# Two graph message-passing layers with residual layer normalization

A Trainium2 kernel in raw Bass, and a series of changes to it. Each change is traced through the code, then its result is given.

The kernel keeps features transposed and works on 8 blocks of 512 nodes, each engine running its own program ordered by counting semaphores. A first phase forms `x0` from `x`, `W1` and `W2`: the tensor engine fills `hw_ps`, the vector engine sums half of each block over k, and the scalar engine and Pool produce the other half through `prods`. The main loop then multiplies 64 row tiles of the adjacency into `acc_ps`, adds bias, relu and residual into `y`, and normalizes it through `centre`, `square`, `variance`, `inverse_root` and `scale_row`. The 64 column tiles in the `wt` ring are turned into weights by the vector and scalar engines and, twelve steps behind the row tiles, multiplied with `msg`, then added into `sumT`, which is normalized and stored. SBUF and PSUM of the first phase are released when its `first` stacks close and are taken again by main-loop buffers.

## The reference

~~~python
import numpy as np
import jax
import jax.numpy as jnp
def _softmax(x, axis=-1):
    return jax.nn.softmax(x, axis=axis)
def _gelu(x):
    return jax.nn.gelu(x, approximate=True)
def _silu(x):
    return jax.nn.silu(x)
def _sigmoid(x):
    return jax.nn.sigmoid(x)
def _layernorm(x, axis=-1, eps=1e-05):
    m = jnp.mean(x, axis=axis, keepdims=True)
    v = jnp.var(x, axis=axis, keepdims=True)
    return (x - m) / jnp.sqrt(v + eps)
def _scatter_add(tgt, idx, src, axis=0):
    return tgt.at[idx].add(src)
def _segment_sum(src, seg, n):
    return jax.ops.segment_sum(src, seg, n)
kernel_name = 'mk_adj_resnorm_d2_adj_r2_c0c3eb'
def setup_inputs(seed: int=0):
    np.random.seed(seed)
    _w = jnp.asarray
    def _rec_inputs():
        import jax
        import jax.numpy as jnp
        _gk = jax.random.key(seed)
        x = -8.776e-05 + 1 * jax.random.normal(jax.random.fold_in(_gk, 1), (4096, 128), jnp.float32)
        _a = jax.random.bernoulli(jax.random.fold_in(_gk, 2), 0.000976562, (4096, 4096))
        _a = jnp.logical_or(_a, jnp.eye(4096, dtype=bool))
        _af = _a.astype(jnp.float32)
        _af = _af * jax.random.uniform(jax.random.fold_in(_gk, 3), (4096, 4096), jnp.float32, 0.05, 1)
        adj = _af
        return (x, adj)
    x, adj = _rec_inputs()
    def _L0_gnn_setup():
        import jax, jax.numpy as jnp
        import numpy as np
        N = 10000
        D = 128
        F = 128
        K = F // 8
        key = jax.random.key(seed)
        k1, k2, k3, k4, k5 = jax.random.split(key, 5)
        h = jax.random.normal(k1, (N, D), dtype=jnp.float32)
        adj = jax.random.uniform(k2, (N, N), dtype=jnp.float32)
        W1 = jax.random.normal(k3, (D, K), dtype=jnp.float32) * 0.05
        W2 = jax.random.normal(k4, (K, D, F), dtype=jnp.float32) * 0.05
        b = jax.random.normal(k5, (K, F), dtype=jnp.float32) * 0.05
        return {'h': h, 'adj': adj, 'W1': W1, 'W2': W2, 'b': b}
    _L0_gnn_all = _L0_gnn_setup()
    _L0_gnn_in = {k: v for k, v in _L0_gnn_all.items() if k in ('W1', 'W2', 'b')}
    del _L0_gnn_all
    def _L1_gnn_setup():
        import jax, jax.numpy as jnp
        import numpy as np
        N = 4096
        D = 128
        CUTOFF = 1.0
        MU = 1.0
        SIGMA = 0.5
        def sensitivity(r, mu, sigma):
            return jnp.exp(-(1.0 / r - 1.0 / mu) ** 2 / (2.0 * sigma * sigma))
        key = jax.random.key(seed)
        k_z, k_d, k_w = jax.random.split(key, 3)
        z = jax.random.normal(k_z, (N, D), dtype=jnp.float32)
        dist_matrix = jax.random.uniform(k_d, (N, N), dtype=jnp.float32) * 2.0 + 0.05
        W = jax.random.normal(k_w, (D, D), dtype=jnp.float32)
        B = jnp.zeros((D,), dtype=jnp.float32)
        return {'z': z, 'dist_matrix': dist_matrix, 'W': W, 'B': B}
    _L1_gnn_all = _L1_gnn_setup()
    _L1_gnn_in = {k: v for k, v in _L1_gnn_all.items() if k in ('W', 'B')}
    del _L1_gnn_all
    return {'x': x, 'adj': adj, 'L0_gnn_W1': _L0_gnn_in['W1'], 'L0_gnn_W2': _L0_gnn_in['W2'], 'L0_gnn_b': _L0_gnn_in['b'], 'L1_gnn_W': _L1_gnn_in['W'], 'L1_gnn_B': _L1_gnn_in['B']}
def reference(x, adj, L0_gnn_W1, L0_gnn_W2, L0_gnn_b, L1_gnn_W, L1_gnn_B):
    import jax
    import jax.numpy as jnp
    def _L0_gnn_ref(h, adj, W1, W2, b):
        import jax, jax.numpy as jnp
        import numpy as np
        N = 10000
        D = 128
        F = 128
        K = F // 8
        node = h @ W1
        hw = jnp.einsum('nc,kcf->nkf', h, W2)
        x = jnp.einsum('nk,nkf->nf', node, hw)
        x = adj @ x
        x = x + node @ b
        return jax.nn.relu(x)
    def _L1_gnn_ref(z, dist_matrix, W, B):
        import jax, jax.numpy as jnp
        import numpy as np
        N = 4096
        D = 128
        CUTOFF = 1.0
        MU = 1.0
        SIGMA = 0.5
        def sensitivity(r, mu, sigma):
            return jnp.exp(-(1.0 / r - 1.0 / mu) ** 2 / (2.0 * sigma * sigma))
        msg = z @ W + B
        sens = sensitivity(dist_matrix, MU, SIGMA)
        weights = jnp.where(dist_matrix < CUTOFF, sens, 0.0)
        return weights @ msg
    x = _layernorm(x + _L0_gnn_ref(x, adj, L0_gnn_W1, L0_gnn_W2, L0_gnn_b), axis=-1)
    x = _layernorm(x + _L1_gnn_ref(x, adj, L1_gnn_W, L1_gnn_B), axis=-1)
    return x
_drawn_inputs = setup_inputs
def setup_inputs(seed=0):
    import zlib
    import numpy as np
    out = dict(_drawn_inputs(seed))
    spreads = {'L1_gnn_B': (0.0, 0.592)}
    factors = {}
    for name, (base, spread) in spreads.items():
        noise = np.random.default_rng([zlib.crc32(name.encode()), seed]).standard_normal(out[name].shape)
        drawn = base * np.exp(spread * noise) if base else spread * noise
        out[name] = jnp.asarray(drawn.astype(out[name].dtype))
    for name, factor in factors.items():
        out[name] = (out[name] * factor).astype(out[name].dtype)
    return out
~~~

## The kernel

This version passes the check below.

~~~python
from contextlib import ExitStack
import concourse.bass as bass
from concourse import mybir
F32 = mybir.dt.float32
F32R = mybir.dt.float32r
ALU = mybir.AluOpType
ACT = mybir.ActivationFunctionType
P = 128
CH = 4
BW = CH * P
EPS = 1e-5
TINY = 2.0 ** -60
ROW_RING = 4
WT_RING = 8
LATE_SLOTS = 2
L1_BANKS = 4
HW_BANKS = (4, 2)
COL_LAG = 12
SPLIT = ()
SPLIT_LEAD = 2
DVE_SQUARED = (0, 1, 2, 3, 4, 5, 6, 7)
def at_least(engine, semaphore, count):
    if count > 0:
        engine.wait_ge(semaphore, count)
def block_of(tensor, index):
    return tensor[:, bass.ds(index * BW, BW)]
def flat(tile):
    return tile.rearrange("p c n -> p (c n)")
def gnn_kernel(nc, adjT, xT, W1, W1T, W2, b0, W, B, outT):
    NB = adjT.shape[0]
    K = W1.shape[1]
    D = xT.shape[0]
    N = NB * BW
    KG = CH
    QUARTERS = K // KG
    HALF = CH // 2
    GROUPS = HALF * QUARTERS
    STEPS = HALF * K
    FOLDS = HALF * (K.bit_length() - 1)
    TILES = NB * NB
    assert D == P and xT.shape[1] == N and HALF == 2 and NB == WT_RING
    def mask_step(m):
        return exp_step(m) - 1
    def exp_step(m):
        return 2 * m + 1 if m < 6 else m + COL_LAG - 5
    def is_split(i):
        return i % NB in SPLIT
    def splits_before(i):
        return (i // NB) * len(SPLIT) + len([g for g in SPLIT if g < i % NB])
    def split_tile(n):
        return (n // len(SPLIT)) * NB + SPLIT[n % len(SPLIT)]
    def on_dve(m):
        return m % NB in DVE_SQUARED
    def on_dve_before(m):
        return (m // NB) * len(DVE_SQUARED) + len([g for g in DVE_SQUARED if g < m % NB])
    def on_act_before(m):
        return m - on_dve_before(m)
    STEP_COUNT = TILES + COL_LAG + 1
    masks_at = {}
    exps_at = {}
    for m in range(TILES):
        masks_at.setdefault(mask_step(m), []).append(m)
        exps_at.setdefault(exp_step(m), []).append(m)
    with ExitStack() as ctx:
        def sb(name, shape, dt=F32, stack=ctx):
            return stack.enter_context(nc.sbuf_tensor(name, shape, dt))
        def psum(name, shape, stack=ctx):
            return stack.enter_context(nc.psum_tensor(name, shape, F32))
        def sem(name):
            return ctx.enter_context(nc.semaphore(name))
        x0 = sb("x0", [P, NB * CH, P])
        if SPLIT:
            x0_hi = sb("x0_hi", [P, len(SPLIT) * CH, P], F32R)
            x0_lo = sb("x0_lo", [P, len(SPLIT) * CH, P], F32R)
        sumT = sb("sumT", [P, N])
        row_in = [sb(f"row_in_{s}", [P, CH, BW]) for s in range(ROW_RING)]
        wt = [sb(f"wt_{s}", [P, CH, BW]) for s in range(WT_RING - LATE_SLOTS)]
        x_row = sb("x_row", [P, 2, BW])
        W_sb = sb("W_sb", [P, P])
        W1_sb = sb("W1_sb", [P, K])
        W1T_sb = sb("W1T_sb", [K, P])
        b0_sb = sb("b0_sb", [K, P])
        W1b = sb("W1b", [P, P])
        B_sb = sb("B_sb", [P, CH, P])
        mean_w = sb("mean_w", [P, P])
        centre_w = sb("centre_w", [P, P])
        with ExitStack() as first:
            node = sb("node", [P, 2, CH, K], F32, first)
            x_in = sb("x_in", [P, 2, BW], F32, first)
            x_hi = sb("x_hi", [P, 2, BW], F32R, first)
            x_lo = sb("x_lo", [P, 2, BW], F32R, first)
            part_acc = sb("part_acc", [P, HALF, P], F32, first)
            W2_in = sb("W2_in", [P, K, P], F32, first)
            W2_hi = sb("W2_hi", [P, K, P], F32R, first)
            W2_lo = sb("W2_lo", [P, K, P], F32R, first)
            prods = sb("prods", [P, HALF, K, P], F32, first)
        wt += [sb(f"wt_{s}", [P, CH, BW]) for s in range(WT_RING - LATE_SLOTS, WT_RING)]
        if SPLIT:
            adj_hi = [sb(f"adj_hi_{s}", [P, CH, BW], F32R) for s in range(2)]
            adj_lo = [sb(f"adj_lo_{s}", [P, CH, BW], F32R) for s in range(2)]
        y = sb("y", [P, BW])
        sq = sb("sq", [P, 2, BW])
        rstd = sb("rstd", [P, 2, BW])
        x1T = y
        msg = sb("msg", [P, 2, CH, P])
        acc_ps = psum("acc_ps", [P, 2, BW])
        node_ps = [acc_ps[:, s, 0:CH * K] for s in range(2)]
        with ExitStack() as first:
            hw_ps = [psum(f"hw_ps_{half}", [P, banks, KG, P], first) for half, banks in enumerate(HW_BANKS)]
        l1_ps = psum("l1_ps", [P, L1_BANKS, BW])
        yc_ps = psum("yc_ps", [P, BW])
        var_ps = psum("var_ps", [P, BW])
        w1b_ps = var_ps[:, 0:P]
        msg_ps = var_ps.rearrange("p (c f) -> p c f", f=P)
        var2_ps = [yc_ps, var_ps]
        const_in = sem("const_in")
        w1_in = sem("w1_in")
        w2_in = [sem(f"w2_in_{q}") for q in range(QUARTERS)]
        x_in_sem = [sem(f"x_in_{s}") for s in range(2)]
        x_row_in = [sem(f"x_row_in_{s}") for s in range(2)]
        row_tile_in = [sem(f"row_tile_in_{s}") for s in range(ROW_RING)]
        wt_in = [sem(f"wt_in_{s}") for s in range(WT_RING)]
        mean_w_filled = sem("mean_w_filled")
        centre_w_filled = sem("centre_w_filled")
        sum_cleared = sem("sum_cleared")
        w1b_made = sem("w1b_made")
        w1b_copied = sem("w1b_copied")
        w2_hi_made = sem("w2_hi_made")
        w2_lo_made = sem("w2_lo_made")
        x_hi_made = sem("x_hi_made")
        x_lo_made = sem("x_lo_made")
        node_made = sem("node_made")
        node_copied = sem("node_copied")
        hw_made = [sem(f"hw_made_{h}") for h in range(2)]
        prods_made = sem("prods_made")
        fold_step = sem("fold_step")
        sum_step = sem("sum_step")
        x0_hi_made = sem("x0_hi_made")
        x0_lo_made = sem("x0_lo_made")
        adj_hi_made = sem("adj_hi_made")
        adj_lo_made = sem("adj_lo_made")
        row_tile_done = sem("row_tile_done")
        acc_done = sem("acc_done")
        y_made = sem("y_made")
        yc_made = sem("yc_made")
        sq_made = sem("sq_made")
        var_made = sem("var_made")
        ln_var_made = sem("ln_var_made")
        rstd_made = sem("rstd_made")
        x1_made = sem("x1_made")
        x1_added = sem("x1_added")
        msg_made = sem("msg_made")
        msg_copied = sem("msg_copied")
        mask_made = sem("mask_made")
        ln_made = sem("ln_made")
        inv_made = sem("inv_made")
        dve_square_made = sem("dve_square_made")
        act_square_made = sem("act_square_made")
        wts_made = sem("wts_made")
        col_tile_done = sem("col_tile_done")
        sum_added = sem("sum_added")
        yc2_made = sem("yc2_made")
        sq2_made = sem("sq2_made")
        var2_made = sem("var2_made")
        ln_var2_made = sem("ln_var2_made")
        rstd2_made = sem("rstd2_made")
        out_made = sem("out_made")
        out_stored = sem("out_stored")
        CONSTS = 4 * 16
        block = ctx.enter_context(nc.Block())
        def load_W2(queue, q):
            ks = slice(q * KG, (q + 1) * KG)
            queue.dma_start(W2_in[:, ks, :], W2[ks].rearrange("k c f -> c k f")).then_inc(w2_in[q], 16)
        @block.sync
        def _(sp):
            def load_row_tile(i):
                before = i - ROW_RING
                if before >= 0 and is_split(before):
                    sp.wait_ge(adj_lo_made, splits_before(before) + 1)
                elif before >= 0:
                    sp.wait_ge(row_tile_done, before + 1)
                sp.dma_start(row_in[i % ROW_RING][:, :, :], adjT[i // NB, i % NB]).then_inc(row_tile_in[i % ROW_RING], 16)
            def load_wt(t):
                at_least(sp, col_tile_done, t - WT_RING + 1)
                sp.dma_start(wt[t % WT_RING][:, :, :], adjT[t % NB, t // NB]).then_inc(wt_in[t % WT_RING], 16)
            def load_x_row(r):
                at_least(sp, y_made, r - 1)
                sp.dma_start(x_row[:, r % 2, :], block_of(xT, r)).then_inc(x_row_in[r % 2], 16)
            def load_x(g):
                at_least(sp, x_lo_made, g - 1)
                at_least(sp, node_made, g - 1)
                sp.dma_start(x_in[:, g % 2, :], block_of(xT, g)).then_inc(x_in_sem[g % 2], 16)
            load_x(0)
            for q in range(1, QUARTERS):
                load_W2(sp, q)
            load_x(1)
            sp.dma_start(W1T_sb[:, :], W1T).then_inc(const_in, 16)
            sp.dma_start(b0_sb[:, :], b0).then_inc(const_in, 16)
            sp.dma_start(W_sb[:, :], W).then_inc(const_in, 16)
            sp.dma_start(B_sb[:, :, :], B).then_inc(const_in, 16)
            load_x_row(0)
            for g in (2, 3):
                load_x(g)
            for i in range(ROW_RING):
                load_row_tile(i)
            for t in range(WT_RING - LATE_SLOTS):
                load_wt(t)
            for g in range(4, NB):
                load_x(g)
            sp.wait_ge(sum_step, NB * STEPS)
            sp.wait_ge(fold_step, NB * FOLDS)
            for t in range(WT_RING - LATE_SLOTS, WT_RING):
                load_wt(t)
            for i in range(TILES + COL_LAG):
                if i % NB == 1 and i // NB + 1 < NB:
                    load_x_row(i // NB + 1)
                if i + ROW_RING < TILES:
                    load_row_tile(i + ROW_RING)
                t = i - COL_LAG
                if t >= 0 and t + WT_RING < TILES:
                    load_wt(t + WT_RING)
            for j in range(NB):
                sp.wait_ge(out_made, j + 1)
                sp.dma_start(block_of(outT, j), block_of(sumT, j)).then_inc(out_stored, 16)
            sp.wait_ge(out_stored, 16 * NB)
        @block.tensor
        def _(pe):
            def node_product(g):
                s = g % 2
                pe.wait_ge(x_in_sem[s], 16 * (g // 2 + 1))
                at_least(pe, node_copied, g - 1)
                for c in range(CH):
                    mm = pe.matmul(node_ps[s][:, c * K:(c + 1) * K], x_in[:, s, c * P:(c + 1) * P], W1_sb[:, :],
                                   start=True, stop=True)
                mm.then_inc(node_made, 1)
            def hidden(g):
                s = g % 2
                pe.wait_ge(x_lo_made, g + 1)
                for n in range(GROUPS):
                    for half in range(2):
                        banks = HW_BANKS[half]
                        if half == 0:
                            c, q = n % 2, n // 2
                            at_least(pe, sum_step, g * STEPS + (n - banks) // 2 * 2 * KG + 2 * KG)
                        else:
                            c, q = HALF + n // QUARTERS, n % QUARTERS
                            at_least(pe, prods_made, g * GROUPS + n + 1 - banks)
                        if g == 0:
                            pe.wait_ge(w2_lo_made, q + 1)
                        out = hw_ps[half][:, n % banks, :, :]
                        nodes = slice(c * P, (c + 1) * P)
                        ks = slice(q * KG, (q + 1) * KG)
                        pe.matmul(out, x_hi[:, s, nodes], W2_hi[:, ks, :], start=True, stop=False)
                        pe.matmul(out, x_hi[:, s, nodes], W2_lo[:, ks, :], start=False, stop=False)
                        pe.matmul(out, x_lo[:, s, nodes], W2_hi[:, ks, :], start=False,
                                  stop=True).then_inc(hw_made[half], 1)
                    if n == GROUPS // 2 - 1 and g + 1 < NB:
                        node_product(g + 1)
            def row_tile(i):
                r, g = i // NB, i % NB
                acc = acc_ps[:, r % 2, :]
                if g == 0:
                    at_least(pe, y_made, r - 1)
                if is_split(i):
                    n = splits_before(i)
                    if r == 0:
                        pe.wait_ge(x0_lo_made, n + 1)
                    pe.wait_ge(adj_lo_made, n + 1)
                    hi, lo = adj_hi[n % 2], adj_lo[n % 2]
                    for c in range(CH):
                        k = SPLIT.index(g) * CH + c
                        pe.matmul(acc, x0_hi[:, k, :], hi[:, c, :], start=(g == 0 and c == 0), stop=False)
                        pe.matmul(acc, x0_hi[:, k, :], lo[:, c, :], start=False, stop=False)
                        mm = pe.matmul(acc, x0_lo[:, k, :], hi[:, c, :], start=False, stop=False)
                else:
                    if r == 0:
                        pe.wait_ge(sum_step, (g + 1) * STEPS)
                        pe.wait_ge(fold_step, (g + 1) * FOLDS)
                    pe.wait_ge(row_tile_in[i % ROW_RING], 16 * (i // ROW_RING + 1))
                    for c in range(CH):
                        mm = pe.matmul(acc, x0[:, g * CH + c, :], row_in[i % ROW_RING][:, c, :],
                                       start=(g == 0 and c == 0), stop=False)
                mm.then_inc(row_tile_done, 1)
            def node_bias(r):
                pe.wait_ge(x_row_in[r % 2], 16 * (r // 2 + 1))
                if r == 0:
                    pe.wait_ge(w1b_copied, 1)
                pe.matmul(acc_ps[:, r % 2, :], W1b[:, :], x_row[:, r % 2, :], start=False, stop=True).then_inc(acc_done, 1)
            def centre(r):
                pe.wait_ge(y_made, r + 1)
                if r == 0:
                    pe.wait_ge(centre_w_filled, 2)
                pe.matmul(yc_ps[:, :], centre_w[:, :], y[:, :], start=True, stop=True).then_inc(yc_made, 1)
            def variance(r):
                pe.wait_ge(sq_made, r + 1)
                at_least(pe, msg_copied, r)
                pe.matmul(var_ps[:, :], mean_w[:, :], sq[:, 0, :], start=True, stop=True).then_inc(var_made, 1)
            def messages(r):
                pe.wait_ge(x1_made, r + 1)
                pe.wait_ge(ln_var_made, r + 1)
                for c in range(CH):
                    mm = pe.matmul(msg_ps[:, c, :], x1T[:, c * P:(c + 1) * P], W_sb[:, :], start=True, stop=True)
                mm.then_inc(msg_made, 1)
            def col_tile(t):
                c, j = t // NB, t % NB
                if j == 0:
                    pe.wait_ge(msg_copied, c + 1)
                at_least(pe, sum_added, t - L1_BANKS + 1)
                pe.wait_ge(wts_made, t + 1)
                for k in range(CH):
                    mm = pe.matmul(l1_ps[:, t % L1_BANKS, :], msg[:, c % 2, k, :], wt[t % WT_RING][:, k, :],
                                   start=(k == 0), stop=(k == CH - 1))
                mm.then_inc(col_tile_done, 1)
            def centre2(j):
                pe.wait_ge(sum_added, TILES - NB + j + 1)
                at_least(pe, out_made, j - 1)
                pe.matmul(acc_ps[:, j % 2, :], centre_w[:, :], block_of(sumT, j), start=True,
                          stop=True).then_inc(yc2_made, 1)
            def variance2(j):
                pe.wait_ge(sq2_made, j + 1)
                at_least(pe, ln_var2_made, j - 1)
                pe.matmul(var2_ps[j % 2][:, :], mean_w[:, :], sq[:, j % 2, :], start=True,
                          stop=True).then_inc(var2_made, 1)
            pe.wait_ge(w1_in, 16)
            node_product(0)
            for g in range(NB):
                hidden(g)
            pe.wait_ge(const_in, CONSTS)
            pe.wait_ge(sum_step, NB * STEPS)
            pe.wait_ge(prods_made, NB * GROUPS)
            pe.matmul(w1b_ps, W1T_sb[:, :], b0_sb[:, :], start=True, stop=True).then_inc(w1b_made, 1)
            pe.wait_ge(mean_w_filled, 1)
            for i in range(STEP_COUNT + 2):
                r, g = i // NB, i % NB
                if i < TILES:
                    row_tile(i)
                    if g == NB - 1:
                        node_bias(r)
                if g == 0 and 1 <= r <= NB:
                    centre(r - 1)
                if g == 3 and 1 <= r <= NB:
                    messages(r - 1)
                t = i - COL_LAG
                if 0 <= t < TILES:
                    col_tile(t)
                if g == 1 and 1 <= r <= NB:
                    variance(r - 1)
                j = t - (TILES - NB)
                if 0 <= j - 1 < NB:
                    centre2(j - 1)
                if 0 <= j - 2 < NB:
                    variance2(j - 2)
        @block.scalar
        def _(act):
            def copy_node(g):
                s = g % 2
                act.wait_ge(node_made, g + 1)
                at_least(act, sum_step, (g - 1) * STEPS)
                at_least(act, prods_made, (g - 1) * GROUPS)
                act.activation(node[:, s, :, :], node_ps[s].rearrange("p (c k) -> p c k", k=K),
                               ACT.Copy).then_inc(node_copied, 1)
            def first_stage(g):
                s = g % 2
                act.wait_ge(node_copied, g + 1)
                for n in range(GROUPS):
                    c2, q = n // QUARTERS, n % QUARTERS
                    act.wait_ge(hw_made[1], g * GROUPS + n + 1)
                    if q == 0:
                        at_least(act, fold_step, (g - 1) * FOLDS + (c2 + 1) * FOLDS // HALF)
                    for kk in range(KG):
                        k = q * KG + kk
                        op = act.activation(prods[:, c2, k, :], hw_ps[1][:, n % HW_BANKS[1], kk, :], ACT.Copy,
                                            scale=node[:, s, HALF + c2, k:k + 1])
                    op.then_inc(prods_made, 1)
                    if n == GROUPS - 3 and g + 1 < NB:
                        copy_node(g + 1)
            def take_ln(t):
                w = wt[t % WT_RING]
                act.wait_ge(mask_made, t + 1)
                act.activation(w[:, :, :], w[:, :, :], ACT.Ln, bias=TINY).then_inc(ln_made, 1)
            def take_inverse(t):
                w = wt[t % WT_RING]
                act.wait_ge(ln_made, t + 1)
                act.activation(w[:, :, :], w[:, :, :], ACT.Exp, scale=-1.0).then_inc(inv_made, 1)
            def take_square(t):
                w = wt[t % WT_RING]
                act.wait_ge(inv_made, t + 1)
                act.activation(w[:, :, :], w[:, :, :], ACT.Square, bias=-1.0).then_inc(act_square_made, 1)
            def take_exp(t):
                w = wt[t % WT_RING]
                if on_dve(t):
                    act.wait_ge(dve_square_made, on_dve_before(t) + 1)
                    act.activation(w[:, :, :], w[:, :, :], ACT.Exp, bias=-2.0, scale=-2.0).then_inc(wts_made, 1)
                else:
                    act.wait_ge(act_square_made, on_act_before(t) + 1)
                    act.activation(w[:, :, :], w[:, :, :], ACT.Exp, scale=-2.0).then_inc(wts_made, 1)
            def square(r):
                act.wait_ge(yc_made, r + 1)
                at_least(act, var_made, r)
                act.activation(sq[:, 0, :], yc_ps[:, :], ACT.Square).then_inc(sq_made, 1)
            def inverse_root(r):
                act.wait_ge(var_made, r + 1)
                at_least(act, x1_made, r)
                act.activation(rstd[:, 0, :], var_ps[:, :], ACT.Ln, bias=EPS).then_inc(ln_var_made, 1)
                act.wait_ge(ln_var_made, r + 1)
                act.activation(rstd[:, 0, :], rstd[:, 0, :], ACT.Exp, scale=-0.5).then_inc(rstd_made, 1)
            def square2(j):
                act.wait_ge(yc2_made, j + 1)
                at_least(act, var2_made, j - 1)
                act.activation(sq[:, j % 2, :], acc_ps[:, j % 2, :], ACT.Square).then_inc(sq2_made, 1)
            def inverse_root2(j):
                act.wait_ge(var2_made, j + 1)
                at_least(act, out_made, j - 1)
                act.activation(rstd[:, j % 2, :], var2_ps[j % 2][:, :], ACT.Ln, bias=EPS).then_inc(ln_var2_made, 1)
                act.wait_ge(ln_var2_made, j + 1)
                act.activation(rstd[:, j % 2, :], rstd[:, j % 2, :], ACT.Exp, scale=-0.5).then_inc(rstd2_made, 1)
            act.dma_start(W1_sb[:, :], W1).then_inc(w1_in, 16)
            load_W2(act, 0)
            act.preload_act_table_set("natural_log_exp_and_others")
            copy_node(0)
            for g in range(NB):
                first_stage(g)
            left = []
            for i in range(STEP_COUNT + 2):
                r, g = i // NB, i % NB
                if g == 1 and 1 <= r <= NB:
                    square(r - 1)
                if g == 2 and 1 <= r <= NB:
                    inverse_root(r - 1)
                for t in exps_at.get(i, []):
                    take_ln(t)
                    take_inverse(t)
                for t in left:
                    take_exp(t)
                left = []
                for t in exps_at.get(i, []):
                    if on_dve(t):
                        left.append(t)
                    else:
                        take_square(t)
                        take_exp(t)
                j = i - COL_LAG - (TILES - NB)
                if 0 <= j - 2 < NB:
                    inverse_root2(j - 2)
                if 0 <= j - 1 < NB:
                    square2(j - 1)
        @block.vector
        def _(dve):
            def round_x(g):
                s = g % 2
                dve.wait_ge(x_in_sem[s], 16 * (g // 2 + 1))
                for half in range(2):
                    at_least(dve, hw_made[half], (g - 1) * GROUPS)
                dve.tensor_copy(x_hi[:, s, :], x_in[:, s, :]).then_inc(x_hi_made, 1)
                dve.wait_ge(x_hi_made, g + 1)
                dve.tensor_tensor(x_lo[:, s, :], x_in[:, s, :], x_hi[:, s, :], ALU.subtract).then_inc(x_lo_made, 1)
            def sum_over_k(g):
                s = g % 2
                dve.wait_ge(node_copied, g + 1)
                for q in range(QUARTERS):
                    dve.wait_ge(hw_made[0], g * GROUPS + 2 * q + 2)
                    for kk in range(KG):
                        for c in range(HALF):
                            k = q * KG + kk
                            acc = part_acc[:, c, :]
                            hw = hw_ps[0][:, (2 * q + c) % HW_BANKS[0], kk, :]
                            scale = node[:, s, c, k:k + 1]
                            at_least(dve, sum_step, g * STEPS + 2 * k + c - 1)
                            if k == 0:
                                dve.tensor_scalar(acc, hw, scale, None, ALU.mult).then_inc(sum_step, 1)
                            else:
                                out = x0[:, g * CH + c, :] if k == K - 1 else acc
                                dve.scalar_tensor_tensor(out=out, in0=hw, scalar=scale, in1=acc, op0=ALU.mult,
                                                         op1=ALU.add).then_inc(sum_step, 1)
                    if q == 1 and g + 1 < NB:
                        round_x(g + 1)
            def split_x0(g):
                n = SPLIT.index(g)
                mine = slice(n * CH, (n + 1) * CH)
                whole = slice(g * CH, (g + 1) * CH)
                dve.wait_ge(sum_step, (g + 1) * STEPS)
                dve.wait_ge(fold_step, (g + 1) * FOLDS)
                dve.tensor_copy(x0_hi[:, mine, :], x0[:, whole, :]).then_inc(x0_hi_made, 1)
                dve.wait_ge(x0_hi_made, n + 1)
                dve.tensor_tensor(x0_lo[:, mine, :], x0[:, whole, :], x0_hi[:, mine, :],
                                  ALU.subtract).then_inc(x0_lo_made, 1)
            def split_row_tile(i):
                n = splits_before(i)
                hi, lo = adj_hi[n % 2], adj_lo[n % 2]
                whole = row_in[i % ROW_RING]
                dve.wait_ge(row_tile_in[i % ROW_RING], 16 * (i // ROW_RING + 1))
                if n >= 2:
                    dve.wait_ge(row_tile_done, split_tile(n - 2) + 1)
                dve.tensor_copy(flat(hi[:, :, :]), flat(whole[:, :, :])).then_inc(adj_hi_made, 1)
                dve.wait_ge(adj_hi_made, n + 1)
                dve.tensor_tensor(flat(lo[:, :, :]), flat(whole[:, :, :]), flat(hi[:, :, :]),
                                  ALU.subtract).then_inc(adj_lo_made, 1)
            def mask(t):
                w = flat(wt[t % WT_RING][:, :, :])
                dve.wait_ge(wt_in[t % WT_RING], 16 * (t // WT_RING + 1))
                dve.scalar_tensor_tensor(out=w, in0=w, scalar=1.0, in1=w, op0=ALU.is_lt,
                                         op1=ALU.mult).then_inc(mask_made, 1)
            def take_square(t):
                w = flat(wt[t % WT_RING][:, :, :])
                dve.wait_ge(inv_made, t + 1)
                dve.scalar_tensor_tensor(out=w, in0=w, scalar=2.0, in1=w, op0=ALU.subtract,
                                         op1=ALU.mult).then_inc(dve_square_made, 1)
            def residual(r):
                dve.wait_ge(acc_done, r + 1)
                at_least(dve, msg_made, r)
                at_least(dve, x1_added, r)
                dve.scalar_tensor_tensor(out=y[:, :], in0=acc_ps[:, r % 2, :], scalar=0.0, in1=x_row[:, r % 2, :],
                                         op0=ALU.max, op1=ALU.add).then_inc(y_made, 1)
            def scale_row(r):
                dve.wait_ge(rstd_made, r + 1)
                dve.wait_ge(yc_made, r + 1)
                dve.tensor_tensor(x1T[:, :], yc_ps[:, :], rstd[:, 0, :], ALU.mult).then_inc(x1_made, 1)
            def add_row(r):
                dve.wait_ge(x1_made, r + 1)
                if r == 0:
                    dve.wait_ge(sum_cleared, 1)
                at_least(dve, sum_added, (r - 1) * NB + r + 1 if r + (r - 1) * NB <= NB * r - 3 else (r - 2) * NB + r + 1)
                dve.tensor_tensor(block_of(sumT, r), block_of(sumT, r), x1T[:, :], ALU.add).then_inc(x1_added, 1)
            def copy_messages(r):
                dve.wait_ge(msg_made, r + 1)
                at_least(dve, col_tile_done, (r - 1) * NB)
                dve.tensor_tensor(msg[:, r % 2, :, :], msg_ps[:, :, :], B_sb[:, :, :], ALU.add).then_inc(msg_copied, 1)
            def add_part(t):
                j = t % NB
                dve.wait_ge(col_tile_done, t + 1)
                at_least(dve, sum_added, t - NB + 1)
                if NB * (j + 1) + 2 < t + COL_LAG + 1:
                    dve.wait_ge(x1_added, j + 1)
                dve.tensor_tensor(block_of(sumT, j), l1_ps[:, t % L1_BANKS, :], block_of(sumT, j),
                                  ALU.add).then_inc(sum_added, 1)
            def split_W2(q):
                ks = slice(q * KG, (q + 1) * KG)
                dve.wait_ge(w2_in[q], 16)
                dve.tensor_copy(W2_hi[:, ks, :], W2_in[:, ks, :]).then_inc(w2_hi_made, 1)
                dve.wait_ge(w2_hi_made, q + 1)
                dve.tensor_tensor(W2_lo[:, ks, :], W2_in[:, ks, :], W2_hi[:, ks, :],
                                  ALU.subtract).then_inc(w2_lo_made, 1)
            def finish(j):
                dve.wait_ge(rstd2_made, j + 1)
                dve.tensor_tensor(block_of(sumT, j), acc_ps[:, j % 2, :], rstd[:, j % 2, :],
                                  ALU.mult).then_inc(out_made, 1)
            round_x(0)
            for q in range(QUARTERS):
                split_W2(q)
            for g in range(NB):
                sum_over_k(g)
                if g - 1 in SPLIT:
                    split_x0(g - 1)
            for half in range(2):
                dve.wait_ge(hw_made[half], NB * GROUPS)
            dve.wait_ge(fold_step, NB * FOLDS)
            for i in range(SPLIT_LEAD):
                if is_split(i):
                    split_row_tile(i)
            if NB - 1 in SPLIT:
                split_x0(NB - 1)
            dve.wait_ge(w1b_made, 1)
            dve.tensor_copy(W1b[:, :], w1b_ps).then_inc(w1b_copied, 1)
            for i in range(STEP_COUNT + 4):
                r, g = i // NB, i % NB
                if g == 0 and 1 <= r <= NB:
                    residual(r - 1)
                if g == 4 and 1 <= r <= NB:
                    copy_messages(r - 1)
                if 0 <= i - COL_LAG - 1 < TILES:
                    add_part(i - COL_LAG - 1)
                if i + SPLIT_LEAD < TILES and is_split(i + SPLIT_LEAD):
                    split_row_tile(i + SPLIT_LEAD)
                for t in masks_at.get(i, []):
                    mask(t)
                if g == 2 and 1 <= r <= NB:
                    scale_row(r - 1)
                    add_row(r - 1)
                for t in exps_at.get(i, []):
                    if on_dve(t):
                        take_square(t)
                j = i - COL_LAG - (TILES - NB) - 3
                if 0 <= j < NB:
                    finish(j)
        @block.gpsimd
        def _(pool):
            def fold(g):
                step = g * FOLDS
                for c2 in range(HALF):
                    pool.wait_ge(prods_made, g * GROUPS + (c2 + 1) * QUARTERS)
                    left = K // 2
                    while left:
                        out = x0[:, bass.ds(g * CH + HALF + c2, 1), :] if left == 1 else prods[:, c2, 0:left, :]
                        if left < K // 2:
                            pool.wait_ge(fold_step, step)
                        pool.tensor_tensor(out, prods[:, c2, 0:left, :], prods[:, c2, left:2 * left, :],
                                           ALU.add).then_inc(fold_step, 1)
                        step = step + 1
                        left //= 2
            pool.memset(mean_w[:, :], 1.0 / D).then_inc(mean_w_filled, 1)
            pool.memset(centre_w[:, :], -1.0 / D).then_inc(centre_w_filled, 1)
            pool.wait_ge(centre_w_filled, 1)
            pool.affine_select(out=centre_w[:, :], in_=centre_w[:, :], pattern=[[-1, P]], compare_op=ALU.not_equal,
                               fill=1.0 - 1.0 / D, base=0, channel_multiplier=1).then_inc(centre_w_filled, 1)
            pool.memset(sumT[:, :], 0.0).then_inc(sum_cleared, 1)
            for g in range(NB):
                fold(g)
def kernel(x, adj, L0_gnn_W1, L0_gnn_W2, L0_gnn_b, L1_gnn_W, L1_gnn_B):
    import numpy as np
    import concourse.bacc as bacc
    from concourse.bass_utils import run_bass_kernel_spmd
    x, adj, W1, W2, b0, W, B = (np.asarray(a) for a in (x, adj, L0_gnn_W1, L0_gnn_W2, L0_gnn_b, L1_gnn_W, L1_gnn_B))
    n, d = x.shape
    blocks = n // BW
    adjT = adj.reshape(blocks, BW, blocks, CH, P).transpose(0, 2, 4, 3, 1)
    arrays = {
        "adjT": adjT, "xT": x.T, "W1": W1, "W1T": W1.T, "W2": W2, "b0": b0, "W": W,
        "B": np.broadcast_to(B, (P, CH, d)),
    }
    arrays = {f"{name}_dram": np.ascontiguousarray(a) for name, a in arrays.items()}
    nc = bacc.Bacc("TRN2", target_bir_lowering=False, num_devices=1)
    args = [nc.dram_tensor(name, a.shape, mybir.dt.from_np(a.dtype), kind="ExternalInput").ap()
            for name, a in arrays.items()]
    outT = nc.dram_tensor("outT_dram", (d, n), F32, kind="ExternalOutput").ap()
    gnn_kernel(nc, *args, outT)
    result = run_bass_kernel_spmd(nc, [arrays], core_ids=[0])
    return np.ascontiguousarray(result.results[0]["outT_dram"].T)
~~~

## The check

Each version is built for the chip and then run in the instruction-level simulator with its race detector on. The run must end, and the outputs must be finite and agree with the reference within bounds. A version can fail by a data race (a PSUM bank conflict among them), a semaphore race, a deadlock, NaN or inf, wrong values, a read of memory that it has not written, or a refusal by the build. The simulator fills memory that was never written with NaN and refuses most reads of bytes that still belong to an earlier tile.

## Change 1, to the kernel above

~~~diff
--- before.py
+++ after.py
@@ -168,9 +168,6 @@
         out_stored = sem("out_stored")
         CONSTS = 4 * 16
         block = ctx.enter_context(nc.Block())
-        def load_W2(queue, q):
-            ks = slice(q * KG, (q + 1) * KG)
-            queue.dma_start(W2_in[:, ks, :], W2[ks].rearrange("k c f -> c k f")).then_inc(w2_in[q], 16)
         @block.sync
         def _(sp):
             def load_row_tile(i):
@@ -190,9 +187,14 @@
                 at_least(sp, x_lo_made, g - 1)
                 at_least(sp, node_made, g - 1)
                 sp.dma_start(x_in[:, g % 2, :], block_of(xT, g)).then_inc(x_in_sem[g % 2], 16)
+            def load_W2(q):
+                ks = slice(q * KG, (q + 1) * KG)
+                sp.dma_start(W2_in[:, ks, :], W2[ks].rearrange("k c f -> c k f")).then_inc(w2_in[q], 16)
             load_x(0)
+            load_W2(0)
+            sp.dma_start(W1_sb[:, :], W1).then_inc(w1_in, 16)
             for q in range(1, QUARTERS):
-                load_W2(sp, q)
+                load_W2(q)
             load_x(1)
             sp.dma_start(W1T_sb[:, :], W1T).then_inc(const_in, 16)
             sp.dma_start(b0_sb[:, :], b0).then_inc(const_in, 16)
@@ -414,8 +416,6 @@
                 act.activation(rstd[:, j % 2, :], var2_ps[j % 2][:, :], ACT.Ln, bias=EPS).then_inc(ln_var2_made, 1)
                 act.wait_ge(ln_var2_made, j + 1)
                 act.activation(rstd[:, j % 2, :], rstd[:, j % 2, :], ACT.Exp, scale=-0.5).then_inc(rstd2_made, 1)
-            act.dma_start(W1_sb[:, :], W1).then_inc(w1_in, 16)
-            load_W2(act, 0)
             act.preload_act_table_set("natural_log_exp_and_others")
             copy_node(0)
             for g in range(NB):
@@ -507,13 +507,12 @@
                                          op1=ALU.mult).then_inc(dve_square_made, 1)
             def residual(r):
                 dve.wait_ge(acc_done, r + 1)
-                at_least(dve, msg_made, r)
-                at_least(dve, x1_added, r)
+                at_least(dve, yc_made, r)
                 dve.scalar_tensor_tensor(out=y[:, :], in0=acc_ps[:, r % 2, :], scalar=0.0, in1=x_row[:, r % 2, :],
                                          op0=ALU.max, op1=ALU.add).then_inc(y_made, 1)
             def scale_row(r):
                 dve.wait_ge(rstd_made, r + 1)
-                dve.wait_ge(yc_made, r + 1)
+                at_least(dve, msg_made, r)
                 dve.tensor_tensor(x1T[:, :], yc_ps[:, :], rstd[:, 0, :], ALU.mult).then_inc(x1_made, 1)
             def add_row(r):
                 dve.wait_ge(x1_made, r + 1)
~~~

The change moves the `W1_sb` load and the first `W2_in` quarter to the sync queue, and replaces the `msg_made` and `x1_added` waits in `residual` and the `yc_made` wait in `scale_row`, with `x1T` still naming `y`. Two things are to be checked: whether `residual` writes `y` only after `messages` and `add_row` of the previous row have read it, and whether `scale_row` writes `y` only after `centre` of its row has read it.

`residual(r)` waits `acc_done` for `r + 1`, posted by `node_bias(r)`, which the tensor engine issues at step 8r + 7. Ahead of it stand `messages(r - 1)` at step 8r + 3 and `col_tile(8r - 8)` at step 8r + 4. The Trainium skill's page "TensorE: Matmul & The Clock Gate" has matmuls complete in program order, so `messages` has read `y`. That column tile passed `pe.wait_ge(msg_copied, c + 1)` with c = r - 1, so `copy_messages(r - 1)` had finished. It stands behind `add_row(r - 1)` on the strict FIFO vector queue, so `add_row` has read `y` too.

`scale_row(r)` waits `rstd_made` for `r + 1`. The `Exp` posting it follows an `Ln` that waited `var_made`; `variance(r)` waited `sq_made`; `square(r)` waited `yc_made`, each for `r + 1`. `centre(r)` posts the last, so it has read `y` and filled `yc_ps`.

On the sync queue the `W2_in` and `W1_sb` loads follow `load_x(0)`, which waits for nothing. `w2_in[0]` and `w1_in` each receive 16.

Verdict: it passes the check.

Result: the version passed the check.

## Change 2, on top of change 1

~~~diff
--- before.py
+++ after.py
@@ -16,9 +16,9 @@
 L1_BANKS = 4
 HW_BANKS = (4, 2)
 COL_LAG = 12
-SPLIT = ()
+SPLIT = (1, 2, 3, 5, 6, 7)
 SPLIT_LEAD = 2
-DVE_SQUARED = (0, 1, 2, 3, 4, 5, 6, 7)
+DVE_SQUARED = (1, 3, 5, 7)
 def at_least(engine, semaphore, count):
     if count > 0:
         engine.wait_ge(semaphore, count)
@@ -101,7 +101,7 @@
         y = sb("y", [P, BW])
         sq = sb("sq", [P, 2, BW])
         rstd = sb("rstd", [P, 2, BW])
-        x1T = y
+        x1T = sb("x1T", [P, BW])
         msg = sb("msg", [P, 2, CH, P])
         acc_ps = psum("acc_ps", [P, 2, BW])
         node_ps = [acc_ps[:, s, 0:CH * K] for s in range(2)]
~~~

The change splits six of every eight row tiles into `adj_hi` and `adj_lo`, squares half of the column tiles on the scalar engine, and gives `x1T` its own buffer. Two things are to be checked: whether all SBUF tensors live together, `x0_hi`, `x0_lo` and `x1T` included, fit in a partition, and whether `adj_hi` and `adj_lo` are written only after the last reads of the `first` buffers beneath them.

Ahead of the `first` stack, `x0` and `sumT` take 16,384 bytes a partition each, `row_in` 32,768, six `wt` buffers 49,152 and the small tensors 9,280. `x0_hi` and `x0_lo` hold 6 * 4 * 128 floats, 12,288 bytes each, which makes 148,544. Where `first` is released follow two `wt` buffers (16,384), `adj_hi` and `adj_lo` (32,768), `y` (2,048), `sq` and `rstd` (4,096 each) and `x1T` (2,048): 209,984. The Trainium skill's page "SBUF — State Buffer" gives 224 KiB less 16 KiB of descriptor scratch, 212,992 bytes. No more than 3,008 remain, and `msg`, with 2 * 4 * 128 floats, takes 4,096.

`split_row_tile(1)` is the first writer of `adj_hi` and `adj_lo`. It stands behind waits for 64 on both `hw_made` semaphores and on `fold_step`, which end the reads of `W2_hi`, `W2_lo` and `prods`; `W2_in` was read before `w2_lo_made` let `hidden` start. That reuse is ordered.

The allocation of `msg` has no room, so the kernel cannot be built.

Verdict: the build refuses it.

Result: the version was refused by the build.

~~~text
AssertionError: ran out of SBUF while allocating tensor msg (dt.float32[128, 2, 4, 128]); need 4096B, have 2848B (base=226496, top=229344)
  line 624, in kernel: gnn_kernel(nc, *args, outT)
  line 105, in gnn_kernel: msg = sb("msg", [P, 2, CH, P])
  line 66, in sb: return stack.enter_context(nc.sbuf_tensor(name, shape, dt))
~~~

## Change 3, on top of change 1

This one passes the check and is taken as given; some later changes start from it.

~~~diff
--- before.py
+++ after.py
@@ -16,9 +16,9 @@
 L1_BANKS = 4
 HW_BANKS = (4, 2)
 COL_LAG = 12
-SPLIT = ()
+SPLIT = (1, 3, 5, 7)
 SPLIT_LEAD = 2
-DVE_SQUARED = (0, 1, 2, 3, 4, 5, 6, 7)
+DVE_SQUARED = (1, 3, 5, 6, 7)
 def at_least(engine, semaphore, count):
     if count > 0:
         engine.wait_ge(semaphore, count)
@@ -101,7 +101,7 @@
         y = sb("y", [P, BW])
         sq = sb("sq", [P, 2, BW])
         rstd = sb("rstd", [P, 2, BW])
-        x1T = y
+        x1T = sb("x1T", [P, BW])
         msg = sb("msg", [P, 2, CH, P])
         acc_ps = psum("acc_ps", [P, 2, BW])
         node_ps = [acc_ps[:, s, 0:CH * K] for s in range(2)]
@@ -512,7 +512,7 @@
                                          op0=ALU.max, op1=ALU.add).then_inc(y_made, 1)
             def scale_row(r):
                 dve.wait_ge(rstd_made, r + 1)
-                at_least(dve, msg_made, r)
+                dve.wait_ge(yc_made, r + 1)
                 dve.tensor_tensor(x1T[:, :], yc_ps[:, :], rstd[:, 0, :], ALU.mult).then_inc(x1_made, 1)
             def add_row(r):
                 dve.wait_ge(x1_made, r + 1)
~~~

## Change 4, on top of change 3

~~~diff
--- before.py
+++ after.py
@@ -512,7 +512,7 @@
                                          op0=ALU.max, op1=ALU.add).then_inc(y_made, 1)
             def scale_row(r):
                 dve.wait_ge(rstd_made, r + 1)
-                dve.wait_ge(yc_made, r + 1)
+                at_least(dve, msg_made, r)
                 dve.tensor_tensor(x1T[:, :], yc_ps[:, :], rstd[:, 0, :], ALU.mult).then_inc(x1_made, 1)
             def add_row(r):
                 dve.wait_ge(x1_made, r + 1)
~~~

The change makes `scale_row` wait on `msg_made` for the previous row instead of on `yc_made` for its own row, with `x1T` a buffer separate from `y`. Two things are to be checked: whether the wait on `rstd_made` already orders the read of `yc_ps` after `centre` of that row, and whether `x1T` is overwritten only after the previous row's `messages` has read it.

`scale_row(r)` keeps `dve.wait_ge(rstd_made, r + 1)`. The `Exp` in `inverse_root(r)` posts that count after an `Ln` that waited `var_made` for `r + 1`. `variance(r)`, which posts `var_made`, waited `sq_made` for `r + 1`; `square(r)`, which posts `sq_made`, waited `yc_made` for `r + 1`; and that count comes from the matmul of `centre(r)`. Every link is a completion count of the same row, so `yc_ps` is filled when `scale_row(r)` reads it, and the dropped wait repeated a fact already carried.

`messages(r - 1)` issues four matmuls reading `x1T`, and only the last carries `mm.then_inc(msg_made, 1)`. Matmuls complete in program order, so `msg_made` at r means that all four have read. `at_least(dve, msg_made, r)` asks for exactly r, and for r = 0 it is skipped with no earlier row to protect. On the tensor queue `messages(r - 1)` is issued at step 8r + 3, ahead of `variance(r)` at 8r + 9, so the wait is always met.

Verdict: it passes the check.

Result: the version passed the check.

## Change 5, on top of change 3

~~~diff
--- before.py
+++ after.py
@@ -507,12 +507,13 @@
                                          op1=ALU.mult).then_inc(dve_square_made, 1)
             def residual(r):
                 dve.wait_ge(acc_done, r + 1)
-                at_least(dve, yc_made, r)
+                at_least(dve, msg_made, r)
+                at_least(dve, x1_added, r)
                 dve.scalar_tensor_tensor(out=y[:, :], in0=acc_ps[:, r % 2, :], scalar=0.0, in1=x_row[:, r % 2, :],
                                          op0=ALU.max, op1=ALU.add).then_inc(y_made, 1)
             def scale_row(r):
                 dve.wait_ge(rstd_made, r + 1)
-                dve.wait_ge(yc_made, r + 1)
+                at_least(dve, msg_made, r)
                 dve.tensor_tensor(x1T[:, :], yc_ps[:, :], rstd[:, 0, :], ALU.mult).then_inc(x1_made, 1)
             def add_row(r):
                 dve.wait_ge(x1_made, r + 1)
~~~

The change makes `residual` wait on `msg_made` and `x1_added` instead of `yc_made`, and `scale_row` on `msg_made` instead of `yc_made`, with `x1T` separate from `y`. Two things are to be checked: whether `residual` overwrites `y` only after the previous row's `centre` has read it, and whether `scale_row` reads `yc_ps` only after its own row's `centre` has written it.

`residual(r)` waits `msg_made` for r, posted by `messages(r - 1)`. Those matmuls waited `x1_made` for r, posted by `scale_row(r - 1)`, which waited `rstd_made` for r. That count goes back through `var_made`, `sq_made` and `yc_made`, each at r, to the matmul of `centre(r - 1)`. On the tensor queue, too, `centre(r - 1)` at step 8r precedes `messages(r - 1)` at 8r + 3, and matmuls complete in program order. With `x1T` a separate buffer, `centre` is the only reader of `y`, so `residual(r)` overwrites it after that read. For r = 0 both `at_least` calls are skipped and no earlier row exists.

`scale_row(r)` waits `rstd_made` for `r + 1`. `inverse_root(r)` posted it after `var_made` at `r + 1`; `variance(r)` waited `sq_made` at `r + 1`; `square(r)` read `yc_ps` itself after `yc_made` at `r + 1`. `centre(r)` posts that last count on completion, so `yc_ps` holds row r when `scale_row(r)` reads it.

Verdict: it passes the check.

Result: the version passed the check.

## Change 6, on top of change 1

~~~diff
--- before.py
+++ after.py
@@ -101,7 +101,7 @@
         y = sb("y", [P, BW])
         sq = sb("sq", [P, 2, BW])
         rstd = sb("rstd", [P, 2, BW])
-        x1T = y
+        x1T = sb("x1T", [P, BW])
         msg = sb("msg", [P, 2, CH, P])
         acc_ps = psum("acc_ps", [P, 2, BW])
         node_ps = [acc_ps[:, s, 0:CH * K] for s in range(2)]
@@ -291,7 +291,7 @@
             def centre(r):
                 pe.wait_ge(y_made, r + 1)
                 if r == 0:
-                    pe.wait_ge(centre_w_filled, 2)
+                    pe.wait_ge(centre_w_filled, 1)
                 pe.matmul(yc_ps[:, :], centre_w[:, :], y[:, :], start=True, stop=True).then_inc(yc_made, 1)
             def variance(r):
                 pe.wait_ge(sq_made, r + 1)
@@ -469,6 +469,7 @@
                             if k == 0:
                                 dve.tensor_scalar(acc, hw, scale, None, ALU.mult).then_inc(sum_step, 1)
                             else:
+                                dve.wait_ge(sum_step, g * STEPS + 2 * k + c - 1)
                                 out = x0[:, g * CH + c, :] if k == K - 1 else acc
                                 dve.scalar_tensor_tensor(out=out, in0=hw, scalar=scale, in1=acc, op0=ALU.mult,
                                                          op1=ALU.add).then_inc(sum_step, 1)
~~~

The change gives `x1T` its own buffer, lowers the wait on `centre_w_filled` in `centre` from 2 to 1, and adds a wait on `sum_step` in `sum_over_k`. Two things are to be checked: whether `centre` reads `centre_w` only after `affine_select` has finished writing it, and whether each added `sum_step` wait asks for a count that earlier steps have certainly posted.

Pool posts `centre_w_filled` 1 from the memset and 2 from `affine_select`, then issues the memset of `sumT` and the folds. `centre(0)` waits `y_made` for 1, posted by `residual(0)` after `acc_done` at 1, posted by `node_bias(0)`. That matmul is queued behind `row_tile(0)` to `row_tile(7)`, whose waits `pe.wait_ge(fold_step, (g + 1) * FOLDS)` reach 64. The Trainium skill's page "GPSIMD Engine Reference" has an instruction complete only when all eight cores are done, and each core takes its share of one instruction after finishing the previous. A completed fold therefore has `affine_select` complete behind it, so `centre` reads the finished `centre_w` although its own wait asks for 1.

In `sum_over_k`, step (k, c) of block g has g * 32 + 2k + c steps queued ahead of it, each posting one `sum_step`. The added wait asks for one fewer, the same value as the `at_least` line above it, and for k of 1 or more that value is positive. Its producers are all earlier on the same queue, so the count arrives.

Verdict: it passes the check.

Result: the version passed the check.

## Change 7, on top of change 1

This one passes the check and is taken as given; later changes start from it.

~~~diff
--- before.py
+++ after.py
@@ -101,7 +101,7 @@
         y = sb("y", [P, BW])
         sq = sb("sq", [P, 2, BW])
         rstd = sb("rstd", [P, 2, BW])
-        x1T = y
+        x1T = sb("x1T", [P, BW])
         msg = sb("msg", [P, 2, CH, P])
         acc_ps = psum("acc_ps", [P, 2, BW])
         node_ps = [acc_ps[:, s, 0:CH * K] for s in range(2)]
@@ -168,6 +168,9 @@
         out_stored = sem("out_stored")
         CONSTS = 4 * 16
         block = ctx.enter_context(nc.Block())
+        def load_W2(queue, q):
+            ks = slice(q * KG, (q + 1) * KG)
+            queue.dma_start(W2_in[:, ks, :], W2[ks].rearrange("k c f -> c k f")).then_inc(w2_in[q], 16)
         @block.sync
         def _(sp):
             def load_row_tile(i):
~~~

## Change 8, on top of change 7

~~~diff
--- before.py
+++ after.py
@@ -16,9 +16,9 @@
 L1_BANKS = 4
 HW_BANKS = (4, 2)
 COL_LAG = 12
-SPLIT = ()
+SPLIT = (1, 2, 3, 5, 6, 7)
 SPLIT_LEAD = 2
-DVE_SQUARED = (0, 1, 2, 3, 4, 5, 6, 7)
+DVE_SQUARED = (1, 3, 5, 7)
 def at_least(engine, semaphore, count):
     if count > 0:
         engine.wait_ge(semaphore, count)
~~~

The change splits six of every eight row tiles and squares half of the column tiles on the scalar engine, in a version where `x1T` has its own buffer. Two things are to be checked: whether `split_row_tile` and the load that refills `row_in` stay ordered by `adj_lo_made`, and whether the SBUF tensors live together, `x0_hi`, `x0_lo`, `adj_hi`, `adj_lo` and `x1T` included, fit in a partition.

`split_row_tile(i)` reads `row_in[i % ROW_RING]` twice, and its second instruction, the subtract into `lo`, posts `adj_lo_made`. That subtract runs after `dve.wait_ge(adj_hi_made, n + 1)`, so the copy has also finished. `load_row_tile(i + 4)` finds `is_split(before)` for tile i and waits `adj_lo_made` for `splits_before(before) + 1`: 1 for tile 1, 7 for tile 9. Tiles are split in ascending order, so the count names the right tile, and the refill comes after both reads.

The tensors kept throughout take 123,968 bytes a partition. `x0_hi` and `x0_lo`, 6 * 4 * 128 floats each, add 24,576: 148,544. Once `first` is released, two `wt` buffers add 16,384, `adj_hi` and `adj_lo` 32,768, `y` 2,048, `sq` and `rstd` 8,192 and `x1T` 2,048: 209,984. Usable space is 224 KiB less 16 KiB of scratch, about 212,800, so only about 2,800 bytes are left. `msg` comes next with 2 * 4 * 128 floats, 4,096 bytes. It cannot be placed, and the allocation fails at build.

Verdict: the build refuses it.

Result: the version was refused by the build.

~~~text
AssertionError: ran out of SBUF while allocating tensor msg (dt.float32[128, 2, 4, 128]); need 4096B, have 2848B (base=226496, top=229344)
  line 627, in kernel: gnn_kernel(nc, *args, outT)
  line 105, in gnn_kernel: msg = sb("msg", [P, 2, CH, P])
  line 66, in sb: return stack.enter_context(nc.sbuf_tensor(name, shape, dt))
~~~
